# Ordering on the vector engine between the interleaved layer norm of the last message-passing layer and the residual sum that follows it

A Trainium2 kernel in raw Bass, reviewed for correctness before it was run.

## The reference

~~~python
import numpy as np
import jax
import jax.numpy as jnp
def _softmax(x, axis=-1):
    return jax.nn.softmax(x, axis=axis)
def _gelu(x):
    return jax.nn.gelu(x, approximate=True)
def _silu(x):
    return jax.nn.silu(x)
def _sigmoid(x):
    return jax.nn.sigmoid(x)
def _layernorm(x, axis=-1, eps=1e-05):
    m = jnp.mean(x, axis=axis, keepdims=True)
    v = jnp.var(x, axis=axis, keepdims=True)
    return (x - m) / jnp.sqrt(v + eps)
def _scatter_add(tgt, idx, src, axis=0):
    return tgt.at[idx].add(src)
def _segment_sum(src, seg, n):
    return jax.ops.segment_sum(src, seg, n)
kernel_name = 'mk_gnn_resnorm_d4_gnn_r32_164522'
def setup_inputs(seed: int=0):
    np.random.seed(seed)
    _w = jnp.asarray
    def _rec_inputs():
        import jax
        import jax.numpy as jnp
        _gk = jax.random.key(seed)
        x = -0.000125 + 0.9999 * jax.random.normal(jax.random.fold_in(_gk, 1), (4096, 256), jnp.float32)
        src = jax.random.randint(jax.random.fold_in(_gk, 2), (65536,), 0, 4096, jnp.int32)
        dst = jnp.minimum((4096 * jax.random.uniform(jax.random.fold_in(_gk, 3), (65536,)) ** 2.0).astype(jnp.int32), 131071)
        _o = jnp.argsort(dst, stable=True)
        src = src[_o]
        dst = dst[_o]
        edge_attr_16 = 0.000241658 + 0.999772 * jax.random.normal(jax.random.fold_in(_gk, 12), (65536, 16), jnp.float32)
        edge_weight = jax.random.uniform(jax.random.fold_in(_gk, 14), (65536,), jnp.float32, 0.0, 1)
        return (x, src, dst, edge_attr_16, edge_weight)
    x, src, dst, edge_attr_16, edge_weight = _rec_inputs()
    def _L0_gnn_setup():
        import jax, jax.numpy as jnp
        import numpy as np
        N = 4096
        E = 16384
        G = 128
        D = 256
        L = 5
        FE = 16
        EPS = 1e-05
        key = jax.random.key(seed)
        ks = jax.random.split(key, 24)
        s = 0.05
        x = jax.random.normal(ks[0], (N, D), jnp.float32)
        edge_index = jax.random.randint(ks[1], (2, E), 0, N, jnp.int32)
        edge_attr = jax.random.normal(ks[2], (E, FE), jnp.float32)
        batch = jnp.repeat(jnp.arange(G, dtype=jnp.int32), N // G)
        We = jax.random.normal(ks[3], (L, FE, D), jnp.float32) * s
        be = jnp.zeros((L, D), jnp.float32)
        W1 = jax.random.normal(ks[4], (L, D, 2 * D), jnp.float32) * s
        b1 = jnp.zeros((L, 2 * D), jnp.float32)
        W2 = jax.random.normal(ks[5], (L, 2 * D, D), jnp.float32) * s
        b2 = jnp.zeros((L, D), jnp.float32)
        bn_g = jnp.ones((L, D), jnp.float32)
        bn_b = jnp.zeros((L, D), jnp.float32)
        bn_m = jax.random.normal(ks[6], (L, D), jnp.float32) * 0.1
        bn_v = jax.random.uniform(ks[7], (L, D), jnp.float32, 0.5, 1.5)
        Wv1 = jax.random.normal(ks[8], (L - 1, D, D), jnp.float32) * s
        bv1 = jnp.zeros((L - 1, D), jnp.float32)
        vn_g = jnp.ones((L - 1, D), jnp.float32)
        vn_b = jnp.zeros((L - 1, D), jnp.float32)
        vn_m = jax.random.normal(ks[9], (L - 1, D), jnp.float32) * 0.1
        vn_v = jax.random.uniform(ks[10], (L - 1, D), jnp.float32, 0.5, 1.5)
        Wv2 = jax.random.normal(ks[11], (L - 1, D, D), jnp.float32) * s
        bv2 = jnp.zeros((L - 1, D), jnp.float32)
        vn_emb0 = jnp.zeros((D,), jnp.float32)
        return dict(x=x, edge_index=edge_index, edge_attr=edge_attr, batch=batch, vn_emb0=vn_emb0, We=We, be=be, W1=W1, b1=b1, W2=W2, b2=b2, bn_g=bn_g, bn_b=bn_b, bn_m=bn_m, bn_v=bn_v, Wv1=Wv1, bv1=bv1, vn_g=vn_g, vn_b=vn_b, vn_m=vn_m, vn_v=vn_v, Wv2=Wv2, bv2=bv2)
    _L0_gnn_all = _L0_gnn_setup()
    _L0_gnn_in = {k: v for k, v in _L0_gnn_all.items() if k in ('vn_emb0', 'We', 'be', 'W1', 'b1', 'W2', 'b2', 'bn_g', 'bn_b', 'bn_m', 'bn_v', 'Wv1', 'bv1', 'vn_g', 'vn_b', 'vn_m', 'vn_v', 'Wv2', 'bv2')}
    del _L0_gnn_all
    def _L1_gnn_setup():
        import jax, jax.numpy as jnp
        import numpy as np
        N, E, C = (50000, 25000, 256)
        EPS = 1e-05
        key = jax.random.key(seed)
        ks = jax.random.split(key, 6)
        s = 1.0 / np.sqrt(C)
        return {'x': jax.random.normal(ks[0], (N, C), jnp.float32), 'edge_weight': jax.random.uniform(ks[1], (E,), jnp.float32), 'W_rel': jax.random.normal(ks[2], (C, C), jnp.float32) * s, 'b_rel': jnp.zeros((C,), jnp.float32), 'W_root': jax.random.normal(ks[3], (C, C), jnp.float32) * s, 'gamma': jnp.ones((C,), jnp.float32), 'beta': jnp.zeros((C,), jnp.float32), 'edge_index': jax.random.randint(ks[4], (2, E), 0, N, jnp.int32), 'batch': jnp.zeros((N,), jnp.int32)}
    _L1_gnn_all = _L1_gnn_setup()
    _L1_gnn_in = {k: v for k, v in _L1_gnn_all.items() if k in ('W_rel', 'b_rel', 'W_root', 'gamma', 'beta')}
    del _L1_gnn_all
    def _L2_gnn_setup():
        import jax, jax.numpy as jnp
        import numpy as np
        N = 50000
        E = 25000
        IN = 256
        H = 8
        C = 32
        NEG_SLOPE = 0.2
        key = jax.random.key(seed)
        k0, k1, k2, k3, k4 = jax.random.split(key, 5)
        x = jax.random.normal(k0, (N, IN), jnp.float32)
        edge_index = jax.random.randint(k1, (2, E), 0, N, dtype=jnp.int64)
        W = jax.random.normal(k2, (IN, H * C), jnp.float32) / np.sqrt(IN).astype(np.float32)
        att_src = jax.random.normal(k3, (H, C), jnp.float32) * 0.1
        att_dst = jax.random.normal(k4, (H, C), jnp.float32) * 0.1
        bias = jnp.zeros((H * C,), jnp.float32)
        return {'x': x, 'edge_index': edge_index, 'W': W, 'att_src': att_src, 'att_dst': att_dst, 'bias': bias}
    _L2_gnn_all = _L2_gnn_setup()
    _L2_gnn_in = {k: v for k, v in _L2_gnn_all.items() if k in ('W', 'att_src', 'att_dst', 'bias')}
    del _L2_gnn_all
    def _L3_gnn_setup():
        import jax, jax.numpy as jnp
        import numpy as np
        N_NODES = 50000
        def _gcn_conv(h, src, dst, norm, W, b, n_nodes):
            h = h @ W
            msg = h[src] * norm[:, None]
            out = jax.ops.segment_sum(msg, dst, num_segments=n_nodes)
            return out + b
        key = jax.random.key(seed)
        ks = jax.random.split(key, 9)
        d = 256
        E = 25000
        inp = {'x': jax.random.normal(ks[0], (N_NODES, d), dtype=jnp.float32), 'edge_index': jax.random.randint(ks[1], (2, E), 0, N_NODES, dtype=jnp.int64)}
        scale = 1.0 / np.sqrt(d)
        for i in range(3):
            inp[f'W{i + 1}'] = jax.random.normal(ks[2 + 2 * i], (d, d), dtype=jnp.float32) * scale
            inp[f'b{i + 1}'] = jnp.zeros((d,), dtype=jnp.float32)
        return inp
    _L3_gnn_all = _L3_gnn_setup()
    _L3_gnn_in = {k: v for k, v in _L3_gnn_all.items() if k in ('W1', 'b1', 'W2', 'b2', 'W3', 'b3')}
    del _L3_gnn_all
    return {'x': x, 'src': src, 'dst': dst, 'edge_attr_16': edge_attr_16, 'edge_weight': edge_weight, 'L0_gnn_vn_emb0': _L0_gnn_in['vn_emb0'], 'L0_gnn_We': _L0_gnn_in['We'], 'L0_gnn_be': _L0_gnn_in['be'], 'L0_gnn_W1': _L0_gnn_in['W1'], 'L0_gnn_b1': _L0_gnn_in['b1'], 'L0_gnn_W2': _L0_gnn_in['W2'], 'L0_gnn_b2': _L0_gnn_in['b2'], 'L0_gnn_bn_g': _L0_gnn_in['bn_g'], 'L0_gnn_bn_b': _L0_gnn_in['bn_b'], 'L0_gnn_bn_m': _L0_gnn_in['bn_m'], 'L0_gnn_bn_v': _L0_gnn_in['bn_v'], 'L0_gnn_Wv1': _L0_gnn_in['Wv1'], 'L0_gnn_bv1': _L0_gnn_in['bv1'], 'L0_gnn_vn_g': _L0_gnn_in['vn_g'], 'L0_gnn_vn_b': _L0_gnn_in['vn_b'], 'L0_gnn_vn_m': _L0_gnn_in['vn_m'], 'L0_gnn_vn_v': _L0_gnn_in['vn_v'], 'L0_gnn_Wv2': _L0_gnn_in['Wv2'], 'L0_gnn_bv2': _L0_gnn_in['bv2'], 'L1_gnn_W_rel': _L1_gnn_in['W_rel'], 'L1_gnn_b_rel': _L1_gnn_in['b_rel'], 'L1_gnn_W_root': _L1_gnn_in['W_root'], 'L1_gnn_gamma': _L1_gnn_in['gamma'], 'L1_gnn_beta': _L1_gnn_in['beta'], 'L2_gnn_W': _L2_gnn_in['W'], 'L2_gnn_att_src': _L2_gnn_in['att_src'], 'L2_gnn_att_dst': _L2_gnn_in['att_dst'], 'L2_gnn_bias': _L2_gnn_in['bias'], 'L3_gnn_W1': _L3_gnn_in['W1'], 'L3_gnn_b1': _L3_gnn_in['b1'], 'L3_gnn_W2': _L3_gnn_in['W2'], 'L3_gnn_b2': _L3_gnn_in['b2'], 'L3_gnn_W3': _L3_gnn_in['W3'], 'L3_gnn_b3': _L3_gnn_in['b3']}
def reference(x, src, dst, edge_attr_16, edge_weight, L0_gnn_vn_emb0, L0_gnn_We, L0_gnn_be, L0_gnn_W1, L0_gnn_b1, L0_gnn_W2, L0_gnn_b2, L0_gnn_bn_g, L0_gnn_bn_b, L0_gnn_bn_m, L0_gnn_bn_v, L0_gnn_Wv1, L0_gnn_bv1, L0_gnn_vn_g, L0_gnn_vn_b, L0_gnn_vn_m, L0_gnn_vn_v, L0_gnn_Wv2, L0_gnn_bv2, L1_gnn_W_rel, L1_gnn_b_rel, L1_gnn_W_root, L1_gnn_gamma, L1_gnn_beta, L2_gnn_W, L2_gnn_att_src, L2_gnn_att_dst, L2_gnn_bias, L3_gnn_W1, L3_gnn_b1, L3_gnn_W2, L3_gnn_b2, L3_gnn_W3, L3_gnn_b3):
    import jax
    import jax.numpy as jnp
    def _L0_gnn_ref(x, edge_index, edge_attr, batch, vn_emb0, We, be, W1, b1, W2, b2, bn_g, bn_b, bn_m, bn_v, Wv1, bv1, vn_g, vn_b, vn_m, vn_v, Wv2, bv2):
        import jax, jax.numpy as jnp
        import numpy as np
        N = 4096
        E = 16384
        G = 128
        D = 256
        L = 5
        FE = 16
        EPS = 1e-05
        src, dst = (edge_index[0], edge_index[1])
        vn = jnp.tile(vn_emb0[None, :], (G, 1))
        h = x
        for l in range(L):
            h_in = h + vn[batch]
            emsg = jax.nn.relu(h_in[src] + edge_attr @ We[l] + be[l])
            agg = jax.ops.segment_sum(emsg, dst, num_segments=N)
            t = h_in + agg
            t = jax.nn.relu(t @ W1[l] + b1[l]) @ W2[l] + b2[l]
            t = (t - bn_m[l]) * (bn_g[l] * jax.lax.rsqrt(bn_v[l] + EPS)) + bn_b[l]
            if l < L - 1:
                t = jax.nn.relu(t)
            h = t + h_in
            if l < L - 1:
                vt = jax.ops.segment_sum(h_in, batch, num_segments=G) + vn
                z = vt @ Wv1[l] + bv1[l]
                z = (z - vn_m[l]) * (vn_g[l] * jax.lax.rsqrt(vn_v[l] + EPS)) + vn_b[l]
                z = jax.nn.relu(z) @ Wv2[l] + bv2[l]
                vn = vn + z
        return h
    def _L1_gnn_ref(x, edge_weight, W_rel, b_rel, W_root, gamma, beta, edge_index, batch):
        import jax, jax.numpy as jnp
        import numpy as np
        N, E, C = (50000, 25000, 256)
        EPS = 1e-05
        src, dst = (edge_index[0], edge_index[1])
        msg = x[src] * edge_weight[:, None]
        agg = jax.ops.segment_sum(msg, dst, num_segments=x.shape[0])
        out = agg @ W_rel.T + b_rel + x @ W_root.T
        mean = out.mean(axis=0)
        var = out.var(axis=0)
        out = (out - mean) * jax.lax.rsqrt(var + EPS) * gamma + beta
        out = jax.nn.relu(out)
        out = jax.nn.relu(out + x)
        return out
    def _L2_gnn_ref(x, edge_index, W, att_src, att_dst, bias):
        import jax, jax.numpy as jnp
        import numpy as np
        N = 50000
        E = 25000
        IN = 256
        H = 8
        C = 32
        NEG_SLOPE = 0.2
        n = x.shape[0]
        loops = jnp.arange(n, dtype=edge_index.dtype)
        ei = jnp.concatenate([edge_index, jnp.stack([loops, loops], axis=0)], axis=1)
        src, dst = (ei[0], ei[1])
        h = (x @ W).reshape(n, H, C)
        a_src = jnp.sum(h * att_src, axis=-1)
        a_dst = jnp.sum(h * att_dst, axis=-1)
        alpha = jax.nn.leaky_relu(a_src[src] + a_dst[dst], NEG_SLOPE)
        amax = jax.ops.segment_max(alpha, dst, num_segments=n)
        amax = jnp.where(jnp.isfinite(amax), amax, 0.0)
        ex = jnp.exp(alpha - amax[dst])
        denom = jax.ops.segment_sum(ex, dst, num_segments=n)
        coef = ex / (denom[dst] + 1e-16)
        msg = h[src] * coef[:, :, None]
        out = jax.ops.segment_sum(msg, dst, num_segments=n)
        return out.reshape(n, H * C) + bias
    def _L3_gnn_ref(x, edge_index, W1, b1, W2, b2, W3, b3):
        import jax, jax.numpy as jnp
        import numpy as np
        N_NODES = 50000
        def _gcn_conv(h, src, dst, norm, W, b, n_nodes):
            h = h @ W
            msg = h[src] * norm[:, None]
            out = jax.ops.segment_sum(msg, dst, num_segments=n_nodes)
            return out + b
        n = x.shape[0]
        loop = jnp.arange(n, dtype=edge_index.dtype)
        src = jnp.concatenate([edge_index[0], loop])
        dst = jnp.concatenate([edge_index[1], loop])
        deg = jax.ops.segment_sum(jnp.ones_like(dst, dtype=x.dtype), dst, num_segments=n)
        dinv = jnp.where(deg > 0, jax.lax.rsqrt(deg), 0.0)
        norm = dinv[src] * dinv[dst]
        h = _gcn_conv(x, src, dst, norm, W1, b1, n)
        h = jax.nn.relu(h)
        h = _gcn_conv(h, src, dst, norm, W2, b2, n)
        h = jax.nn.relu(h)
        h = _gcn_conv(h, src, dst, norm, W3, b3, n)
        return h
    edge_index = jnp.stack([src, dst])
    batch0 = jnp.zeros((4096,), jnp.int32)
    x = _layernorm(x + _L0_gnn_ref(x, edge_index, edge_attr_16, batch0, L0_gnn_vn_emb0, L0_gnn_We, L0_gnn_be, L0_gnn_W1, L0_gnn_b1, L0_gnn_W2, L0_gnn_b2, L0_gnn_bn_g, L0_gnn_bn_b, L0_gnn_bn_m, L0_gnn_bn_v, L0_gnn_Wv1, L0_gnn_bv1, L0_gnn_vn_g, L0_gnn_vn_b, L0_gnn_vn_m, L0_gnn_vn_v, L0_gnn_Wv2, L0_gnn_bv2), axis=-1)
    x = _layernorm(x + _L1_gnn_ref(x, edge_weight, L1_gnn_W_rel, L1_gnn_b_rel, L1_gnn_W_root, L1_gnn_gamma, L1_gnn_beta, edge_index, batch0), axis=-1)
    x = _layernorm(x + _L2_gnn_ref(x, edge_index, L2_gnn_W, L2_gnn_att_src, L2_gnn_att_dst, L2_gnn_bias), axis=-1)
    x = _layernorm(x + _L3_gnn_ref(x, edge_index, L3_gnn_W1, L3_gnn_b1, L3_gnn_W2, L3_gnn_b2, L3_gnn_W3, L3_gnn_b3), axis=-1)
    return x
_drawn_inputs = setup_inputs
def setup_inputs(seed=0):
    import zlib
    import numpy as np
    out = dict(_drawn_inputs(seed))
    spreads = {'L0_gnn_vn_emb0': (0.0, 0.1),
     'L0_gnn_be': (0.0, 0.8),
     'L0_gnn_b1': (0.0, 0.8),
     'L0_gnn_b2': (0.0, 0.8),
     'L0_gnn_bn_g': (1.0, 0.2),
     'L0_gnn_bn_b': (0.0, 0.8),
     'L0_gnn_bv1': (0.0, 0.8),
     'L0_gnn_vn_g': (1.0, 0.2),
     'L0_gnn_vn_b': (0.0, 0.8),
     'L0_gnn_bv2': (0.0, 0.8),
     'L1_gnn_b_rel': (0.0, 0.8),
     'L1_gnn_gamma': (1.0, 0.566),
     'L1_gnn_beta': (0.0, 0.1),
     'L2_gnn_bias': (0.0, 0.1),
     'L3_gnn_b1': (0.0, 0.1),
     'L3_gnn_b2': (0.0, 0.1),
     'L3_gnn_b3': (0.0, 0.1)}
    factors = {'edge_attr_16': 8.0,
     'edge_weight': 2.668,
     'L0_gnn_We': 8.0,
     'L0_gnn_bn_m': 8.0,
     'L0_gnn_vn_m': 8.0,
     'L1_gnn_W_root': 5.554,
     'L2_gnn_att_src': 4.32,
     'L2_gnn_att_dst': 8.0}
    for name, (base, spread) in spreads.items():
        noise = np.random.default_rng([zlib.crc32(name.encode()), seed]).standard_normal(out[name].shape)
        drawn = base * np.exp(spread * noise) if base else spread * noise
        out[name] = jnp.asarray(drawn.astype(out[name].dtype))
    for name, factor in factors.items():
        out[name] = (out[name] * factor).astype(out[name].dtype)
    return out
~~~

## The kernel before

This version failed with a data race:

~~~text
RaceCondition: Single-core race (core 0)
WRITE(Y) without proper synchronization with prior op READ(Y) which is DVE instruction #4482, but this WRITE is only synchronized with DVE instructions through #4481.
Prior Instruction I-13908 : DVE TensorScalarPtr wait:S[n_stored]>=R[DVE_tmp_13905] out=[dt.float32@tab_set+264:[[528, 128], [1, 256]]] in=[dt.float32@Y_set:R[DVE_tmp_13901][[8192, 128], [1, 256]], 1] op0=AluOpType.mult reverse0=False op1=AluOpType.bypass reverse1=False apply_transpose=False is_tensor_scalar_addr=False is_scalar_tensor_tensor=False is_tensor_tensor_scan=False negate_second_output=False  update:S[n_tab]++1
Current Instruction I-13910 : DVE TensorTensor out=[dt.float32@Y_set:R[DVE_tmp_13917][[8192, 128], [1, 256]]] in=[dt.float32@shared_set+2048:[[3072, 128], [1, 256]], dt.float32@H_set:R[DVE_tmp_13915][[8192, 128], [1, 256]]] op=AluOpType.add 
~~~

Parts that the change does not touch are left out, as marked.

~~~python
import numpy as np
import concourse.bass as bass
from concourse import mybir
from contextlib import ExitStack
F32 = mybir.dt.float32
I32 = mybir.dt.int32
ALU = mybir.AluOpType
ACT = mybir.ActivationFunctionType
AX = mybir.AxisListType
P = 128
N = 4096
D = 256
E = 65536
FE = 16
L = 5
DH = 2 * D
HEADS = 8
C = D // HEADS
NB = N // P
NT = E // P
U = 8
NO = NT // U
OB = 4
NG = NO // OB
RING = OB * U
MT = P // 8
GR = RING // MT
PARTS = P // FE
GW = D + HEADS
AW = D + HEADS + 1
RW = AW + 3
EPS = 1e-5
BIG = 1e38
BF16 = mybir.dt.bfloat16
PLAIN, WEIGHTED = range(2)
def build(nc, x, src, dst, edge_attr, edge_weight, vn_emb0, We, be, W1, b1, W2, b2, bn_g, bn_b, bn_m, bn_v,
# ... lines 37 to 39 left out
    with ctx:
        def sb(name, shape, dt=F32):
            return ctx.enter_context(nc.sbuf_tensor(name, shape, dt))
        def pb(name, shape):
            return ctx.enter_context(nc.psum_tensor(name, shape, F32))
        def sem(name):
            return ctx.enter_context(nc.semaphore(name))
        tables = [nc.dram_tensor(f"node_table{n}", [N, D], F32, kind="Internal").ap() for n in range(2)]
        node_table = tables[0]
        att_table = nc.dram_tensor("att_table", [N, GW], F32, kind="Internal").ap()
        rows_table = nc.dram_tensor("rows_table", [NO * P, U * RW], F32, kind="Internal").ap()
        stack_table = nc.dram_tensor("stack_table", [NO * P, U * P], BF16, kind="Internal").ap()
        H = sb("H", [P, NB * D])
        AGG = sb("AGG", [P, NB * AW])
        Y = sb("Y", [P, NB * D])
# ... lines 55 to 58 left out
        S = sb("S", [P, U, P])
# ... lines 60 to 114 left out
        ST = stk_f[:, U * P:3 * U * P // 2].bitcast(BF16)
# ... lines 116 to 326 left out
        def message_pass(l, loads, loads_behind, first_work, w2, own_loads, next_be):
# ... lines 328 to 333 left out
            with nc.Block() as block:
# ... lines 335 to 343 left out
                    seen(sp)
                    loads_behind(sp)
                @block.gpsimd
                def _(pool):
                    gather_rows(pool, l, tables[l % 2], D)
                @block.tensor
                def _(pe):
                    first_work[0](pe)
                    def encode(i, ob, frees=True):
                        o = NO * l + OB * i + ob
                        pe.wait_ge(stk_in[ob], 16 * (NG * l + i + 1))
                        for u in range(U):
                            if u % 2 == 0:
                                pe.wait_ge(pre_added, U * o + u + 2)
                            ins = nc.tensor.matmul(psE[:, D * u:D * u + D], stk[:, ob, P * u:P * u + P],
                                                   we_stk[:, :], start=True, stop=True)
                            if u == 0 and frees:
                                ins.then_inc(octet_free, 1)
                        ins.then_inc(encoded, U)
                    def turn(n):
                        pe.wait_ge(f_in, n)
                        pe.wait_ge(f_copied, n)
                        for f in range(2):
                            ins = nc.tensor.transpose(psT[:, P * f:P * f + P], tin[:, 0, P * f:P * f + P],
                                                      ident[:, :])
                        ins.then_inc(f_turned, 1)
                    def hid(n):
                        pe.wait_ge(f_copied, n + 1)
                        pe.wait_ge(layer_loaded, own_loads)
                        for j in range(4):
                            for f in range(2):
                                ins = nc.tensor.matmul(psO[:, P * j:P * j + P], w1_sb[:, f, P * j:P * j + P],
                                                       tT[:, 0, P * f:P * f + P], start=(f == 0), stop=(f == 1))
                        ins.then_inc(f_hid, 1)
                    def result(n, half):
                        if half == 0:
                            pe.wait_ge(f_used, n)
                        for j in (2 * half, 2 * half + 1):
                            if j % 2 == 0:
                                pe.wait_ge(f_relu, n + n + half - 1)
                            ins = nc.tensor.matmul(psV[:, 0:D], hT[:, 0, P * j:P * j + P], w2[:, j, :],
                                                   start=(j == 0), stop=(j == 3))
                        if half == 1:
                            ins.then_inc(f_result, 1)
                    encode(0, 0, False)
                    with pe.Fori(0, NG) as i:
                        for ob in range(OB):
                            h = OB * i + ob
                            if ob < OB - 1:
                                encode(i, ob + 1)
                            else:
                                with pe.If(i < NG - 1):
                                    encode(i + 1, 0)
                            cnt = pe.value_load(span_row[0:1, bass.ds(2 * h + 1, 1)], min_val=1, max_val=NB)
                            def unit(first):
                                c = pe.snap(npe)
                                pe.wait_ge(unit_added, c + 2 * U)
                                for u in range(U):
                                    if first:
                                        pe.wait_ge(message, NT * l + U * h + u + 1)
                                    if u % 4 == 0:
                                        pe.wait_ge(onehot_ready, c + u + 4)
                                    ins = nc.tensor.matmul(psA[:, 0:D], S[:, u, :], ring[:, U * ob + u, 0:D],
                                                           start=(u == 0), stop=(u == U - 1))
                                    if u % 4 == 3:
                                        ins.then_inc(onehot_used, 4)
                                pe.reg_add(npe, npe, U)
                            unit(True)
                            with pe.If(cnt > 1):
                                with pe.Fori(1, cnt):
                                    n = pe.snap(nf_pe)
                                    result(n, 0)
                                    unit(False)
                                    turn(n)
                                    result(n, 1)
                                    hid(n)
                                    pe.reg_add(nf_pe, nf_pe, 1)
                    pe.drain().then_inc(octet_free, 1 if l < L - 1 else 2)
                    n = pe.snap(nf_pe)
                    result(n, 0)
                    turn(n)
                    result(n, 1)
                    hid(n)
                    result(n + 1, 0)
                    result(n + 1, 1)
                    pe.drain()
                    for s in (f_turned, f_turned, f_hid, f_hid, f_result):
                        pe.sem_inc(s, 1)
                    pe.reg_add(nf_pe, nf_pe, 3)
                @block.scalar
                def _(act):
                    nc.scalar.copy(whole(AGG, D, AW), whole(Hc)).then_inc(sums_start, 1)
                    first_work[1](act)
                    for r in done_act:
                        act.reg_mov(r, 0)
                    def relu(n):
                        act.wait_ge(f_hid, n)
                        act.wait_ge(f_result, n)
                        act.wait_ge(layer_loaded, own_loads)
                        for j in range(4):
                            ins = nc.scalar.activation(hT[:, 0, P * j:P * j + P], psO[:, P * j:P * j + P],
                                                       ACT.Relu, bias=b1_col[:, j:j + 1])
                            if j % 2 == 1:
                                ins.then_inc(f_relu, 1)
                    def copy(n):
                        act.wait_ge(f_turned, n + 1)
                        nc.scalar.copy(tT[:, 0, :], psT[:, 0:D]).then_inc(f_copied, 1)
                    def move(n, b1, b2):
                        act.wait_ge(f_tab, n)
                        if next_be is not None:
                            act.dma_start(tables[(l + 1) % 2][bass.ds(b2 * P, P), :], tab[:, 0, 0:D]
                                          ).then_inc(f_stored, 16)
                        else:
                            act.dma_start(tab[:, 0, 0:D], x[bass.ds(b1 * P, P), :]).then_inc(f_stored, 16)
                    def norm_step(b):
                        if next_be is None:
                            k = act.snap(nn_act)
                            act.wait_ge(n_tab, k)
                            act.dma_start(tables[(l + 1) % 2][bass.ds(b * P, P), :], tab[:, 1, 0:D]
                                          ).then_inc(n_stored, 16)
                            act.wait_ge(n_in, k)
                            nc.scalar.activation(rstd[:, 0:1], mv[:, 0, 1:2], ACT.Sqrt, bias=eps[:, 0:1]
                                                 ).then_inc(n_root, 1)
                            act.reg_add(nn_act, nn_act, 1)
                    act.reg_mov(nn_act, 1)
                    with act.Fori(0, NG) as i:
                        for ob in range(OB):
                            lo, cnt = span_of(act, OB * i + ob)
                            for q in range(U * ob, U * ob + U):
                                act.wait_ge(pre_added, NT * l + RING * i + q + U + 1)
                                nc.scalar.activation(ring[:, q, 0:D], ring[:, q, 0:D], ACT.Relu
                                                     ).then_inc(message, 1)
                            next_indices(act, l, i, ob)
                            with act.If(cnt > 1):
                                with act.Fori(1, cnt) as j:
                                    n = act.snap(nf_act)
                                    relu(n)
                                    copy(n)
                                    move(n, a_block(act.snap(done_act[0])), a_block(act.snap(done_act[1])))
                                    norm_step(a_block(act.snap(done_act[2])))
                                    act.reg_mov(done_act[2], done_act[1])
                                    act.reg_mov(done_act[1], done_act[0])
                                    act.reg_mov(done_act[0], a_block(lo + j - 1))
                                    act.reg_add(nf_act, nf_act, 1)
                    n = act.snap(nf_act)
                    relu(n)
                    copy(n)
                    move(n, a_block(act.snap(done_act[0])), a_block(act.snap(done_act[1])))
                    norm_step(a_block(act.snap(done_act[2])))
                    relu(n + 1)
                    act.drain()
                    act.sem_inc(f_copied, 2)
                    move(n + 1, NB - 1, a_block(act.snap(done_act[0])))
                    norm_step(a_block(act.snap(done_act[1])))
                    if next_be is not None:
                        move(n + 2, None, NB - 1)
                    else:
                        act.wait_ge(f_stored, (n + 2) * 16)
                        act.sem_inc(f_stored, 16)
                        norm_step(a_block(act.snap(done_act[0])))
                        act.wait_ge(n_tab, act.snap(nn_act))
                        act.dma_start(tables[(l + 1) % 2][(NB - 1) * P:NB * P, :], tab[:, 1, 0:D]
                                      ).then_inc(n_stored, 16)
                        act.wait_ge(n_stored, act.snap(nn_act) * 16 + 16)
                        act.sem_inc(loads_seen, 1)
                    act.sem_inc(f_relu, 2)
                    act.reg_add(nf_act, nf_act, 3)
                    act.wait_ge(f_stored, act.snap(nf_act) * 16)
                    act.sem_inc(loads_seen, 1)
                @block.vector
                def _(dve):
                    nc.vector.memset(psA[:, 0:D], 0.0)
                    dve.reg_mov(last_blk, 0)
                    for r in done_dve:
                        dve.reg_mov(r, 0)
                    dve.reg_mov(nn_dve, 1)
                    dve.drain()
                    first_work[2](dve)
                    dve.wait_ge(sums_start, l + 1)
                    def last():
                        return a_block(dve.snap(last_blk))
                    def add_sums():
                        a = block_of(AGG, last(), AW)
                        return nc.vector.tensor_tensor(a, a, psA[:, 0:D], ALU.add)
                    def scaled(n):
                        dve.wait_ge(f_result, n)
                        nc.vector.tensor_tensor(tmp, psV[:, 0:D], bias_row[:, :], ALU.add).then_inc(f_used, 1)
                    def put_in(n, b):
                        dve.wait_ge(f_turned, n)
                        copied(tin[:, 0, :], block_of(AGG, b, AW)).then_inc(f_in, 1)
                    def normalise(b):
                        k = dve.snap(nn_dve)
                        hn = block_of(Hn, b)
                        dve.wait_ge(n_root, k)
                        nc.vector.reciprocal(rstd[:, 0:1], rstd[:, 0:1])
                        dve.drain()
                        nc.vector.tensor_scalar(hn, hn, mv[:, 0, 0:1], rstd[:, 0:1], ALU.subtract, ALU.mult)
                        dve.drain()
                        dve.wait_ge(n_stored, k * 16)
                        copied(tab[:, 1, 0:D], hn).then_inc(n_tab, 1)
                        dve.reg_add(nn_dve, nn_dve, 1)
                    def finish(n, b, before):
                        hn = block_of(Hn, b)
                        if next_be is None:
                            normalise(before)
                        if next_be is not None:
                            nc.vector.scalar_tensor_tensor(hn, tmp, 0.0, block_of(Hc, b), ALU.max, ALU.add)
                            dve.drain()
                            dve.wait_ge(f_stored, n * 16)
                            nc.vector.tensor_tensor(tab[:, 0, 0:D], hn, next_be[:, :], ALU.add).then_inc(f_tab, 1)
                            nc.vector.tensor_tensor(hn, hn, vn[:, :], ALU.add)
                        else:
                            nc.vector.tensor_tensor(hn, tmp, block_of(Hc, b), ALU.add)
                            dve.drain()
                            dve.wait_ge(f_stored, n * 16)
                            nc.vector.tensor_tensor(hn, hn, tab[:, 0, 0:D], ALU.add).then_inc(f_tab, 1)
                            dve.drain()
                            nc.vector.bn_stats(stats[:, 0, :], hn)
                            dve.drain()
                            nc.vector.bn_aggr(mv[:, 0, :], stats[:, 0, :]).then_inc(n_in, 1)
                    with dve.Fori(0, NG) as i:
                        for ob in range(OB):
                            h = OB * i + ob
                            o = NO * l + h
                            lo, cnt = span_of(dve, h)
                            for u in range(U):
                                q = U * ob + u
                                dve.wait_ge(gathered[q], 16 * (NG * l + i + 1))
                                if u == 0:
                                    dve.wait_ge(encoded, U * o + U + OB * U)
                                nc.vector.tensor_tensor(ring[:, q, 0:D], ring[:, q, 0:D],
                                                        psE[:, D * u:D * u + D], ALU.add).then_inc(pre_added, 1)
                            def unit(blk):
                                c = dve.snap(nd)
                                one_hots(dve, h, blk, c, 0)
                                dve.wait_ge(onehot_used, c + U)
                                dve.wait_ge(unit_added, c + U)
                                add_sums().then_inc(unit_added, U)
                                one_hots(dve, h, blk, c, 1)
                                dve.reg_add(nd, nd, U)
                            unit(lo)
                            dve.reg_mov(last_blk, lo)
                            with dve.If(cnt > 1):
                                with dve.Fori(1, cnt) as j:
                                    n = dve.snap(nf_dve)
                                    b = a_block(lo + j)
                                    scaled(n)
                                    unit(b)
                                    dve.drain()
                                    put_in(n, last())
                                    finish(n, a_block(dve.snap(done_dve[1])), a_block(dve.snap(done_dve[2])))
                                    dve.reg_mov(done_dve[2], done_dve[1])
                                    dve.reg_mov(done_dve[1], done_dve[0])
                                    dve.reg_mov(done_dve[0], last_blk)
                                    dve.reg_mov(last_blk, b)
                                    dve.reg_add(nf_dve, nf_dve, 1)
                                    dve.drain()
                    c = dve.snap(nd)
                    n = dve.snap(nf_dve)
                    scaled(n)
                    dve.wait_ge(onehot_used, c + U)
                    dve.wait_ge(unit_added, c + U)
                    add_sums()
                    dve.drain()
                    put_in(n, last())
                    finish(n, a_block(dve.snap(done_dve[1])), a_block(dve.snap(done_dve[2])))
                    dve.drain()
                    scaled(n + 1)
                    dve.drain()
                    finish(n + 1, a_block(dve.snap(done_dve[0])), a_block(dve.snap(done_dve[1])))
                    dve.drain()
                    scaled(n + 2)
                    dve.drain()
                    finish(n + 2, last(), a_block(dve.snap(done_dve[0])))
                    dve.drain()
                    if next_be is None:
                        normalise(last())
                        dve.drain()
                    dve.sem_inc(f_in, 2)
                    dve.reg_add(nf_dve, nf_dve, 3)
        def conv_pass(n, k, bias, w, loads=None):
            final = n == 2
            def block_of(t, b, pitch=D):
                return t[:, bass.ds(b * pitch, D)]
            def a_block(b):
                return nc.s_assert_within(b, 0, NB - 1, skip_runtime_bounds_check_because="a block of the octet")
            with nc.Block() as block:
                @block.sync
                def _(sp):
                    if loads:
                        loads(sp)
                @block.gpsimd
                def _(pool):
                    gather_rows(pool, k, tables[n % 2], D, 1)
                @block.tensor
                def _(pe):
                    def turn(m):
                        pe.wait_ge(f_in, m)
                        pe.wait_ge(f_copied, m)
                        for f in range(2):
                            ins = nc.tensor.transpose(psT[:, P * f:P * f + P], tin[:, 0, P * f:P * f + P],
                                                      ident[:, :])
                        ins.then_inc(f_turned, 1)
                    def result(m):
                        pe.wait_ge(f_copied, m + 1)
                        pe.wait_ge(f_used, m)
                        for f in range(2):
                            ins = nc.tensor.matmul(psO[:, 0:D], tT[:, 0, P * f:P * f + P], w[:, f, :],
                                                   start=(f == 0), stop=(f == 1))
                        ins.then_inc(f_result, 1)
                    with pe.Fori(0, NG) as i:
                        for ob in range(OB):
                            h = OB * i + ob
                            cnt = pe.value_load(span_row[0:1, bass.ds(2 * h + 1, 1)], min_val=1, max_val=NB)
                            def unit(first):
                                c = pe.snap(npe)
                                pe.wait_ge(unit_added, c + 2 * U)
                                for u in range(U):
                                    q = U * ob + u
                                    if first:
                                        pe.wait_ge(gathered[q], 16 * (NG * k + i + 1))
                                    if u % 4 == 0:
                                        pe.wait_ge(onehot_ready, c + u + 4)
                                    ins = nc.tensor.matmul(psA[:, 0:D], S[:, u, :], ring[:, q, 0:D],
                                                           start=(u == 0), stop=(u == U - 1))
                                    if u == 0 and first:
                                        ins.then_inc(octet_free, 1)
                                    if u % 4 == 3:
                                        ins.then_inc(onehot_used, 4)
                                pe.reg_add(npe, npe, U)
                            unit(True)
                            with pe.If(cnt > 1):
                                with pe.Fori(1, cnt):
                                    m = pe.snap(nf_pe)
                                    unit(False)
                                    if not final:
                                        turn(m)
                                        result(m)
                                    pe.reg_add(nf_pe, nf_pe, 1)
                    if not final:
                        m = pe.snap(nf_pe)
                        turn(m)
                        result(m)
                        pe.drain()
                        pe.sem_inc(f_turned, 1)
                        pe.sem_inc(f_result, 1)
                    pe.reg_add(nf_pe, nf_pe, 2)
                @block.scalar
                def _(act):
                    nc.scalar.copy(whole(AGG, D, AW), whole(Y)).then_inc(sums_start, 1)
                    act.reg_mov(done_act[0], 0)
                    act.reg_mov(done_act[1], 0)
                    def copy(m):
                        if final:
                            act.wait_ge(f_in, m)
                            nc.scalar.activation(rstd[:, 0:1], mv[:, 0, 1:2],
                                                 ACT.Sqrt, bias=eps[:, 0:1]).then_inc(f_copied, 1)
                        else:
                            act.wait_ge(f_turned, m + 1)
                            nc.scalar.activation(tT[:, 0, :], psT[:, 0:D], ACT.Relu).then_inc(f_copied, 1)
                    def move(m, b):
                        act.wait_ge(f_tab, m)
                        act.dma_start((out if final else tables[(n + 1) % 2])[bass.ds(b * P, P), :], tab[:, 0, 0:D]
                                      ).then_inc(f_stored, 16)
                    with act.Fori(0, NG) as i:
                        for ob in range(OB):
                            lo, cnt = span_of(act, OB * i + ob)
                            next_indices(act, k, i, ob)
                            with act.If(cnt > 1):
                                with act.Fori(1, cnt) as j:
                                    m = act.snap(nf_act)
                                    copy(m)
                                    move(m, a_block(act.snap(done_act[0])))
                                    act.reg_mov(done_act[0], a_block(lo + j - 1))
                                    act.reg_add(nf_act, nf_act, 1)
                    m = act.snap(nf_act)
                    copy(m)
                    move(m, a_block(act.snap(done_act[0])))
                    if not final:
                        act.drain()
                        act.sem_inc(f_copied, 1)
                    move(m + 1, NB - 1)
                    act.reg_add(nf_act, nf_act, 2)
                    act.wait_ge(f_stored, act.snap(nf_act) * 16)
                    act.sem_inc(loads_seen, 1)
                @block.vector
                def _(dve):
                    nc.vector.memset(psA[:, 0:D], 0.0)
                    dve.reg_mov(last_blk, 0)
                    dve.reg_mov(done_dve[0], 0)
                    if final:
                        nc.vector.tensor_tensor(whole(H), whole(H), over(bias), ALU.add)
                    dve.drain()
                    dve.wait_ge(sums_start, L + n + 1)
                    def last():
                        return a_block(dve.snap(last_blk))
                    def dinv_of(b):
                        return dinv[:, bass.ds(b, 1)]
                    def add_sums():
                        a = block_of(AGG, last(), AW)
                        return nc.vector.tensor_tensor(a, a, psA[:, 0:D], ALU.add)
# ... lines 745 to 812 left out
        def max_pass(k):
            with nc.Block() as block:
# ... lines 815 to 867 left out
                def _(dve):
# ... lines 869 to 877 left out
                    GT, DT = GTp[:, P:2 * P], DTp[:, P:2 * P]
# ... lines 879 to 950 left out
        def attend_pass(loads):
            W = 3 * 2 * HEADS
# ... lines 953 to 1465 left out
        VPE, VDVE = 5, 4
# ... lines 1467 to 1736 left out
        H, Y = Y, H
# ... lines 1738 to 1825 left out
        GRP = 2
# ... lines 1827 to 1957 left out
_INS = ["x", "src", "dst", "edge_attr_16", "edge_weight", "L0_gnn_vn_emb0", "L0_gnn_We", "L0_gnn_be", "L0_gnn_W1",
# ... lines 1959 to 1963 left out
def kernel(**inputs):
# ... lines 1965 to 1968 left out
    for name in _INS:
        a = np.ascontiguousarray(inputs[name])
        arrays[f"in_{name}"] = a
        args.append(nc.dram_tensor(f"in_{name}", a.shape, mybir.dt.from_np(a.dtype), kind="ExternalInput").ap())
    args.append(nc.dram_tensor("out_dram", [N, D], F32, kind="ExternalOutput").ap())
# ... lines 1974 to 1977 left out
~~~

## The change

In the last message-passing layer, the vector engine normalises one finished block per trip while later blocks are still moving through the MLP. It copies the normalised rows into the second half of `tab`, and the scalar engine stores them to the node table. The change adds a vector-engine drain after that copy. The copy's read of the state buffer is then complete before `finish` writes the next block's sum into the same buffer.

~~~diff
--- before.py
+++ after.py
@@ -540,8 +540,9 @@
                         nc.vector.tensor_scalar(hn, hn, mv[:, 0, 0:1], rstd[:, 0:1], ALU.subtract, ALU.mult)
                         dve.drain()
                         dve.wait_ge(n_stored, k * 16)
                         copied(tab[:, 1, 0:D], hn).then_inc(n_tab, 1)
+                        dve.drain()
                         dve.reg_add(nn_dve, nn_dve, 1)
                     def finish(n, b, before):
                         hn = block_of(Hn, b)
                         if next_be is None:
~~~

## The check

The check is the build for the chip, then a run in the instruction-level simulator with its race detector on. The run must end, and the outputs must be finite and agree with the reference within bounds. The ways it can end:

A. it passes
B. a data race: two accesses to the same memory (SBUF, PSUM or DRAM) that nothing orders, a PSUM bank conflict among them
C. a semaphore race: a wait that different increments can meet, or an increment or clear that is not ordered with a wait and can change what the wait sees
D. deadlock or hang: instructions wait on each other for ever, whether the build finds the cycle, the simulator stops, or the run times out
E. NaN or inf turns up in an output or on the way
F. wrong values: finite, but they differ from the reference by more than the check allows
G. a read of memory that was never written or still holds another tile's data, or an access out of bounds
H. the build refuses the kernel: no space, an operand or instruction that the hardware rules do not allow, or a check of the builder such as low-precision accumulation
I. the chip stops the program with an error

## The review, before the run

**The reported pair.** `copied(tab[:, 1, 0:D], hn)` reads `Hn` at block `before`. The next vector instruction is `nc.vector.tensor_tensor(hn, tmp, block_of(Hc, b), ALU.add)`, which writes `Hn` at block `b`. The `done_dve` registers all start at 0, so in the first trips `before` and `b` are both block 0 and the addresses coincide. Later trips use different blocks. The new `dve.drain()` sits between the two on every path, because `finish` calls `normalise` immediately before the write. The drain follows an instruction whose `n_tab` increment fires on its own completion, so it adds no cross-engine wait.

**Other vector pairs in this branch.**
- `reciprocal`, `tensor_scalar` and `copied` are separated by drains.
- The two adds into `hn`, `bn_stats` and `bn_aggr` are also separated by drains.
- Each trip ends in `dve.drain()`, and the tail drains after every `finish` and `scaled`. That orders reuse of `tmp`, `stats`, `mv` and `hn`.
- `put_in` before `normalise` touches `tin` and `AGG` only.

**`mv` and `rstd`.** `bn_aggr` in trip t runs after the wait `n_root >= t`, which the previous Sqrt's increment satisfies, so that Sqrt has read `mv`. The next Sqrt waits for `n_in >= k`, raised by `bn_aggr` after the drained uses of `rstd`. Safe.

**`tab`.** Half 1 is rewritten after `n_stored >= 16k` and stored after `n_tab >= k`, so only one store is in flight. Half 0 is loaded from `x` after `f_tab >= n` and read after `f_stored >= 16n`. The report shows half 1 starting at element 264 of a 528-element row, so the halves do not overlap.

**Counts.** Let T be the trips; 32 blocks give T = 31.
- DVE normalises T+3 times through `finish` and once at the end: 35.
- ACT runs T+3 = 34 `norm_step`s plus one final store: 35 stores.
- The failing run got past k = 1, so `n_root` and `n_stored` already start at 1 and 16 or more. Exact values 1 and 16 are inferred, since the priming code is not shown.
- The last normalise needs `n_root >= 35`, and 1+34 gives 35.
- The final ACT wait is 35·16+16 = 576, and 16+35·16 gives 576.
- `n_in` receives 34 increments against a largest wait of 34.
- `f_stored` reaches 16(n+2) by DMA. ACT waits for that before `act.sem_inc(f_stored, 16)`, so the manual increment cannot stand in for a load.

**Deadlock.** DVE trip n needs ACT's norm step and move of trip n-1. Those need DVE's trip n-1. PE does not wait on the norm semaphores. In the tail, `relu(n + 1)` precedes the second move, and `result(n + 1, ...)` needs only that relu and `scaled(n + 1)`. No cycle.

**Block indices.** A block put in at trip t is finished at t+2 and normalised at t+3. The tail normalises 28, 29, 30 and 31, and ACT's `done_act[2]`, `[1]`, `[0]` and `NB - 1` name the same rows. The load of `x[done_act[0]]` matches next trip's `done_dve[1]`. Early dummy trips write block 0 to the table; the true block 0 overwrites it at trip 4, with stores serialised through `n_stored` and `n_tab`.

**DRAM.** For l = 4 the stores go to `tables[1]` while the gather reads `tables[0]`. ACT waits for the final store before the block ends.

**Numerics.** The branch forms MLP + `Hc` + `x`, then takes mean, variance, Sqrt with `eps` and reciprocal. This matches the layer norm. The first dummy normalise reads older `mv` and `rstd`, but its result is overwritten.

**Least trusted place.** The code reached after the earlier stop deserves the least trust: the rest of layer 4 with its new tail, and the hidden later passes that take over normalised `Hn` and `tables[1]`. A second unordered pair there would show only now. None appears in the visible lines.

Chances: A 0.71, B 0.12, C 0.03, D 0.04, E 0.02, F 0.05, G 0.01, H 0.01, I 0.01.

Forecast: A

## The result

The version passed the check. It also gave the right result on a Trainium2 chip.

## Why

**The reported pair is now ordered by code order and one drain.** The failing run named a vector read of `Y_set` that writes `tab_set+264`. It then named a vector write of `Y_set` that reads `shared_set+2048` and `H_set`. These are `copied(tab[:, 1, 0:D], hn).then_inc(n_tab, 1)` in `normalise`, and `nc.vector.tensor_tensor(hn, tmp, block_of(Hc, b), ALU.add)` in `finish`. No wait or drain stood between them before: the next vector wait in that branch, `dve.wait_ge(f_stored, n * 16)`, comes after the write. In the lines shown, the `n_tab` increment is awaited only by the scalar engine. The new `dve.drain()` closes the gap, and this version passed with no other change.

**Why the bytes coincide.** All `done_dve` registers start at 0, and each trip shifts them by one. If the first trip's `last_blk` is 0 and the second's is 1, then:
- trips 1, 2 and 3 call `finish` with block 0 for both `b` and `before`;
- trip 4 calls it with `b` = 1 and `before` = 0.

So the overlap belongs to the pipeline's fill. The report does not say which of these trips raised it. Blocking the dummy normalise in those trips might also have cleared the report; that was not run.

**`mv` and `rstd` cross two engines.** `normalise` opens with `dve.wait_ge(n_root, k)`, so the scalar engine's Sqrt has read `mv` before `bn_aggr` rewrites it. The Sqrt comes after `act.wait_ge(n_in, k)`, and `n_in` is raised by `bn_aggr` after the drained use of `rstd`. Without the `n_in` wait, the Sqrt could read `mv` before `bn_aggr` has written it (not run); `rstd` would still be covered by the earlier `act.wait_ge(n_tab, k)`.

**`tab` half 1 is a single buffer.** The copy waits for `n_stored >= 16k`, and the store waits for `n_tab >= k`. A wait one store weaker would let the copy overwrite rows still being stored (not run).

**The counts balance for any trip count T.**
- The vector engine normalises T+3 times inside `finish` and once in the tail.
- The scalar engine makes T+3 `norm_step` stores and one last store.
- The last vector wait on `n_root` is `n_root >= T+4`, met by T+3 Sqrts and one earlier increment.
- The last scalar wait on `n_stored` is `n_stored >= 16(T+4)+16`, met by T+4 stores and 16 counted before.

The failing run had executed a `normalise` copy, so the first waits were already satisfied then. The lines that prime the semaphores are left out.

**`tab` half 0 carries `x`.** `move` loads only after `act.wait_ge(f_tab, n)`, and `finish` reads after `f_stored >= 16n`. In the tail, `act.sem_inc(f_stored, 16)` comes only after `act.wait_ge(f_stored, (n + 2) * 16)`, so it cannot pass for a load.

**Not settled.** The runs show that this drain suffices for this check and for the chip run. They do not show which of the other drains are needed, and no run without one of those is shown. The later passes are mostly left out, so for them only the pass itself speaks.

## On a chip

The detector judges ordering, and a simulator pass by itself does not fix the error of the chip's Sqrt table, whose budget the Trainium skill ("ScalarE: Activation LUTs") calls loose. Here the chip run gave the right result, so that point is closed for these inputs and bounds.

## The review in hindsight

The review was right. The deciding step was "The new `dve.drain()` sits between the two on every path, because `finish` calls `normalise` immediately before the write." It also found why the addresses meet, by following the zeroed `done_dve` registers. It then walked the other shared buffers and the tail counts instead of stopping at the reported pair.

One step was looser than it needed to be. "32 blocks give T = 31" rests on `span_of`, whose body is left out. The balance does not need that number: T+4 copies, T+4 stores and T+3 Sqrts meet their waits for any T, given the primed values the review marked as inferred.

## What to carry to other kernels

When a race report names two instructions of one engine, look for a wait or drain between them in code order. An increment that only another engine awaits does not by itself order them. Software pipelines whose index registers start equal can make blocks coincide during the fill that are distinct later, so trace the first few trips with real values. After adding the missing order, recheck the neighbouring buffers and the tail counts, because the earlier run may have stopped before reaching them.
